# A change to a kernel

A Trainium2 kernel in raw Bass. Each change is traced through the code before it is run; then its result is given, and at the end why.

## The inputs

From the reference program:

~~~python
kernel_name = 'mk_decoder_postln_d1_seqx_r4_013bb0'
~~~

The reference program's inputs, by name, type and shape:

~~~text
x: float32 [4, 1024, 256]
ctx_1024: float32 [4, 77, 256]
mask_Bx1x1xS2_ik0: int32 [4, 1, 1, 77]
L0_attn_qkv_w: float32 [768, 256]
L0_attn_proj_w: float32 [256, 256]
L0_attn_proj_b: float32 [256]
L0_attn_slopes: float32 [16]
L0_xattn_Wq: float32 [256, 256]
L0_xattn_bq: float32 [256]
L0_xattn_Wk: float32 [256, 256]
L0_xattn_bk: float32 [256]
L0_xattn_Wv: float32 [256, 256]
L0_xattn_bv: float32 [256]
L0_xattn_Wo: float32 [256, 256]
L0_xattn_bo: float32 [256]
L0_ffn_rw1: float32 [256, 1024]
L0_ffn_rb1: float32 [1024]
L0_ffn_rw2: float32 [1024, 8]
L0_ffn_rb2: float32 [8]
L0_ffn_ew1: float32 [8, 256, 1024]
L0_ffn_eb1: float32 [8, 1024]
L0_ffn_ew2: float32 [8, 1024, 256]
L0_ffn_eb2: float32 [8, 256]
~~~

## The kernel

This version passes the check below. Parts that the changes do not touch are left out, as marked.

~~~python
import numpy as np
import concourse.bass as bass
from concourse import mybir
from contextlib import ExitStack
F32 = mybir.dt.float32
F32R = mybir.dt.float32r
BF16 = mybir.dt.bfloat16
I32 = mybir.dt.int32
U32 = mybir.dt.uint32
ALU = mybir.AluOpType
ACT = mybir.ActivationFunctionType
AX = mybir.AxisListType
P = 128
B, S, C = 4, 1024, 256
T = B * S
TT = T // P
H, D = 16, 16
CK = C // P
CH = 512
TPC = CH // P
HG = 4
NG = B * H // HG
KT = S // P
VW = D + 1
class Scope:
    def __init__(self, nc, stage):
        self.nc, self.stage, self.ctx = nc, stage, ExitStack()
    def __enter__(self):
        self.ctx.__enter__()
        return self
    def __exit__(self, *a):
        return self.ctx.__exit__(*a)
    def sb(self, name, shape, dt):
        return self.ctx.enter_context(self.nc.sbuf_tensor(f"{self.stage}_{name}", shape, dt))
    def pb(self, name, shape=(P, 512), dt=F32):
        return self.ctx.enter_context(self.nc.psum_tensor(f"{self.stage}_{name}", list(shape), dt))
    def sem(self, name):
        return self.ctx.enter_context(self.nc.semaphore(f"{self.stage}_{name}"))
    def block(self):
        return self.ctx.enter_context(self.nc.Block())
# ... lines 41 to 45 left out
def load_stacks(sp, io, g, qs, ks, stack_in):
    for part, qk, tile, row in ((0, 0, qs, 0), (0, 0, qs, 16), (1, 0, qs, 32), (0, 1, ks, 0), (1, 1, ks, 16), (0, 1, ks, 32)):
        src = io["qk_scr"][bass.ds(g.n, 1), part, qk].rearrange("o (h d) t -> (o d) h t", d=D)
        sp.dma_start(tile[row:row + D, :, :].bitcast(F32), src).then_inc(stack_in, 16)
    for part in range(2):
        src = io["bias_scr"][part].rearrange("(h r) t -> r h t", r=16)[:, bass.ds((g.n % HG) * HG, HG), :]
        sp.dma_start(ks[ROW_BIAS + 16 * part:ROW_BIAS + 16 * part + 16, :, :].bitcast(F32), src).then_inc(stack_in, 16)
ROW_BIAS, ROW_MAX, ROWS = 64, 96, P
def fill_rows(eng, qs, ks, q_rows):
    eng.memset(ks[ROW_MAX:ROW_MAX + 2, :, :].bitcast(F32), 1.0)
    for h in range(HG):
        ins = eng.tensor_copy(qs[ROW_BIAS:ROW_MAX, h, :], q_rows[ROW_BIAS:ROW_MAX, :])
    return ins
def stage_qkv(nc, io, keep):
    with Scope(nc, "qkv") as s:
        x_all = s.sb("x_all", [P, CK, T], F32)
        w = s.sb("w", [P, CK, 3 * C], F32)
        w_hi = s.sb("w_hi", [P, CK, 3 * C], F32R)
        w_lo = s.sb("w_lo", [P, CK, 3 * C], F32R)
# ... lines 65 to 80 stand in the diff
        t_ps = [s.pb(f"t_ps{k}") for k in range(4)]
        w_in = s.sem("w_in")
        x_in = [s.sem(f"x_in{c}") for c in range(2)]
        const_in = s.sem("const_in")
        bias_in = s.sem("bias_in")
# ... lines 86 to 90 left out
        v_done = s.sem("v_done")
        y_done = s.sem("y_done")
        t_done = s.sem("t_done")
# ... lines 94 to 99 stand in the diff
        rows_done = s.sem("rows_done")
        block = s.block()
        @block.sync
        def _(sp):
            for c in range(2):
                sp.sem_inc(out_done[c], 256)
            sp.dma_start(w[:, :, :], io["wqkvT"].rearrange("(c p) n -> p c n", p=P)).then_inc(w_in, 16)
# ... lines 107 to 112 stand in the diff
                    n0 = half * (T // 2) + q * (T // 4)
# ... lines 114 to 134 stand in the diff
            sp.wait_ge(rows_done, 2)
            load_stacks(sp, io, Group.of(0), keep["q_stack"], keep["k_stack"], keep["stack_in"])
            for c in range(2):
                sp.wait_ge(out_done[c], 256 * B + 256)
        @block.gpsimd
        def _(pool):
# ... lines 141 to 146 stand in the diff
                    pool.wait_ge(t_done, 8 * i + m + 1)
                    pool.tensor_tensor(y[m % 2][:, :], y_cos[m % 2][:, :], y_sin[m % 2][:, :], ALU.add).then_inc(y_done, 1)
        @block.scalar
        def _(act):
            act.sem_inc(v_done, 2)
# ... lines 152 to 157 stand in the diff
                        act.wait_ge(x_in[half], 32)
                    act.wait_ge(qkv_done, 8 * i + 4 * c + 4)
                    nc.scalar.activation(x_hi[c][:, :, :], x_all[:, :, bass.ds(i * (2 * CH) + c * CH, CH)],
                                         ACT.Copy).then_inc(xhi_done, 1)
                for m in range(8):
                    act.wait_ge(qkv_done, 8 * i + m + 1 + 8)
                    v_out = keep["v"][:, bass.ds(4 * i, 4), m, :].rearrange("p g (h e) -> p g h e", e=VW)
                    nc.scalar.activation(v_out[:, :, :, 0:D], v_ps[m % 2][:, 0:C].rearrange("p (g h d) -> p g h d", g=4, d=D),
                                         ACT.Copy).then_inc(v_done, 1)
                    if m in (4, 7):
                        c = 0 if m == 4 else 1
# ... lines 169 to 195 stand in the diff
                    nc.vector.tensor_tensor(x_lo[c][:, :, :], x_all[:, :, bass.ds(i * (2 * CH) + c * CH, CH)],
                                            x_hi[c][:, :, :].bitcast(F32), ALU.subtract).then_inc(xlo_done, 1)
                for m in range(8):
                    dve.wait_ge(qkv_done, 8 * i + m + 1 + 8)
                    dve.wait_ge(y_done, 8 * i + m + 1)
                    qk = qk_ps[m % 2][:, :].rearrange("p (k h d) -> p k h d", k=2, h=H)
                    swapped = qk_ps[m % 2][:, :].rearrange("p (k h s e) -> p k h s e", k=2, h=H, s=2)[:, :, :, ::-1, :]
                    cos = rope[:, m, 0, :, :].unsqueeze(2).to_broadcast([P, 2, H, D])
                    nc.vector.tensor_tensor(y_cos[m % 2][:, :].rearrange("p (k h d) -> p k h d", k=2, h=H), qk, cos, ALU.mult)
                    for k in range(2):
                        sin = rope[:, m, 1, k, :].rearrange("p (s e) -> p s e", s=2).unsqueeze(1).to_broadcast([P, H, 2, D // 2])
                        ins = nc.vector.tensor_tensor(
                            y_sin[m % 2][:, k * C:(k + 1) * C].rearrange("p (h s e) -> p h s e", h=H, s=2),
                            swapped[:, k], sin, ALU.mult)
                    ins.then_inc(rope_done, 1)
                    if m in (4, 7):
# ... lines 212 to 225 stand in the diff
                    pe.wait_ge(tlo_done, 2 * i + m // 4 + 1)
                for k in range(4):
                    ins = nc.tensor.transpose(t_ps[k][:, (m % 4) * P:(m % 4 + 1) * P], y[m % 2][:, k * P:(k + 1) * P], ident[:, :])
# ... lines 229 to 284 left out
class Place:
    def __init__(self, g, what):
# ... lines 287 to 291 left out
        else:
            short = len(PROLOGUE) + len(FIRST) - len(MIDDLE)
            at, bank0 = short + len(MIDDLE) * n, short + len(MIDDLE) * g.buf
            order = LAST if isinstance(n, int) and n == NG - 1 else MIDDLE
# ... lines 296 to 300 left out
def stage_attention(nc, io, keep):
    with Scope(nc, "att") as s:
        qs = [keep["q_stack"]] + [s.sb(f"q_stack{i}", [P, HG, S], F32R) for i in (1, 2)]
# ... lines 304 to 319 stand in the diff
        neg_top = s.sb("neg_top", [P, 2, HG * 4], F32R)
        neg_top_t = [s.sb(f"neg_top_t{i}", [32, P], F32R) for i in range(2)]
        acc_sb = [s.sb(f"acc_sb{i}", [P, CH], F32) for i in range(2)]
        recip = s.sb("recip", [P, 4, HG], F32)
        att = [s.sb(f"att{i}", [P, 4, HG, D], F32) for i in range(2)]
# ... lines 325 to 332 stand in the diff
        score_done = s.sem("score_done")
        diag_done = s.sem("diag_done")
# ... lines 335 to 341 left out
        top_step = s.sem("top_step")
        top_ready = s.sem("top_ready")
# ... lines 344 to 350 stand in the diff
            sp.wait_ge(ring_free, place.at + 1 + RING)
            sp.dma_start(io["top_scr"][half], neg_top_t[half][:, :].bitcast(F32)).then_inc(top_out[half], 16)
            sp.wait_ge(top_out[half], 16 * g.n + 32)
            sp.dma_start(qs[g.buf][ROW_MAX:ROW_MAX + 2, :, half * CH:(half + 1) * CH].bitcast(F32),
# ... lines 355 to 359 left out
        @block.sync
        def _(sp):
# ... lines 362 to 371 stand in the diff
            def window(g, with_max, has_last):
                if has_last:
                    sp.wait_ge(score_done, TILES * g.n)
                if not isinstance(g.n, int) or g.n < NG - 2:
# ... lines 376 to 378 left out
                    load_stacks(sp, io, new, qs[new.buf], ks[new.buf], stack_in[new.buf])
# ... lines 380 to 386 left out
            last = Group.of(NG - 1)
            store_att(sp, last, 1, Place(last, ("acc", "end")))
            for c in range(2):
                sp.wait_ge(att_out[c], 16 * NG + 16)
        @block.gpsimd
        def _(pool):
            for i in range(3):
                pool.memset(vg[i][:, :, :], 0.0)
            for i in (1, 2):
# ... lines 396 to 398 left out
                fill_rows(pool, qs[i], ks[i], keep["q_rows"]).then_inc(pool_prep, 1)
# ... lines 400 to 405 left out
            def take_v(g):
                dst = vg[g.buf][:, :, 0:HG * VW].unsqueeze(1)
                pool.tensor_copy(dst, keep["v"][:, bass.ds(g.n, 1), :, :]).then_inc(v_ready, 1)
# ... lines 409 to 417 left out
        def _(act):
            act.sem_inc(exp_done, 4)
            act.sem_inc(acc_done, 1)
            def copy_acc(g, c):
                act.wait_ge(pv_done, STEPS * g.n + KT * (c + 1) + 2)
                nc.scalar.activation(acc_sb[c][:, :], a_ps[:, :], ACT.Copy).then_inc(acc_done, 1)
            def window(g, with_max, has_last):
                for st in range(STEPS):
                    c, kt = divmod(st, KT)
# ... lines 427 to 439 left out
            windows(act, window)
            copy_acc(Group.of(NG - 1), 1)
# ... lines 442 to 466 stand in the diff
                nc.vector.tensor_reduce(row_max[half][:, v // 2, v % 2:v % 2 + 1], ring[place.bank][:, :], AX.X, ALU.max).then_inc(ring_free, 1)
# ... lines 468 to 476 stand in the diff
                dve.wait_ge(ring_full, place.at + 1)
                dve.wait_ge(top_out[half], 16 * g.n + 16)
                nc.vector.tensor_copy(neg_top_t[half][:, :], ring[place.bank][0:32, 0:P]).then_inc(ring_free, 1)
            def normalise(g, c, place):
# ... lines 481 to 485 left out
                nc.vector.tensor_tensor(att[c][:, :, :, :], sums[:, :, :, 0:D],
                                        recip[:, :, :].unsqueeze(3).to_broadcast([P, 4, HG, D]), ALU.mult).then_inc(ring_free, 1)
# ... lines 488 to 495 left out
            def window(g, with_max, has_last):
                for st in range(STEPS):
                    c, kt = divmod(st, KT)
                    for h in range(HG):
                        if kt // 4 == c and h % 2 == 0:
                            dve.wait_ge(score_done, TILES * g.n + 4 * st + h + 1)
                            d = s_ps[h][:, (kt % 4) * P:(kt % 4 + 1) * P]
                            slope = slope8[:, bass.ds((g.n % HG) * HG + h, 1)]
                            nc.vector.scalar_tensor_tensor(d, min_mat[:, :], slope, d, ALU.mult, ALU.add).then_inc(diag_done, 1)
# ... lines 505 to 516 left out
            windows(dve, window)
            last = Group.of(NG - 1)
            normalise(last, 1, Place(last, ("acc", "end")))
# ... lines 520 to 526 stand in the diff
                qt, kk = half * 4 + v // 2, v % 2
                pe.wait_ge(ring_free, place.at + 1)
                diag = qt // 4 == kk
                out = ring[place.bank]
                ins = nc.tensor.matmul(out[:, :], qs[g.buf][0:ROW_MAX, h, qt * P:(qt + 1) * P],
                                       ks[g.buf][0:ROW_MAX, h, kk * CH:(kk + 1) * CH], start=True, stop=not diag)
                if diag:
                    ins = nc.tensor.matmul(out[:, (qt % 4) * P:(qt % 4 + 1) * P], min_bf[:, :],
                                           slope_eye[:, 0, bass.ds((g.n % HG) * HG + h, 1), :].rearrange("p o q -> p (o q)"),
                                           start=False, stop=True)
                ins.then_inc(ring_full, 1)
            def transpose_top(g, half, place):
                pe.wait_ge(top_ready, 2 * g.n + half + 1)
                pe.wait_ge(ring_free, place.at + 1)
                nc.tensor.transpose(ring[place.bank][0:32, 0:P], neg_top[:, :, :].rearrange("p a b -> p (a b)").bitcast(F32),
                                    ident[:, :]).then_inc(ring_full, 1)
            def values(g, st):
                c, kt = divmod(st, KT)
# ... lines 545 to 560 left out
            pe.wait_ge(stack_in[0], 128)
# ... lines 562 to 565 left out
            def window(g, with_max, has_last):
                if with_max:
                    n = g.plus(1)
                    pe.wait_ge(stack_in[n.buf], 128 * n.lap + 128)
# ... lines 570 to 601 left out
class Norm:
# ... lines 603 to 609 left out
        self.half = s.sb("half", [P, TPC, 1], F32)
        self.step = s.sem("norm_step")
        self.root_done = s.sem("root_done")
    def apply(self, dve, n, x, out):
# ... lines 614 to 626 left out
        nc.vector.scalar_tensor_tensor(self.half[:, :, :], self.inv[:, :, :], -0.5, self.var[:, :, :], ALU.mult, ALU.mult).then_inc(self.step, 1)
        dve.wait_ge(self.step, at + 5)
        nc.vector.tensor_tensor(self.half[:, :, :], self.half[:, :, :], self.inv[:, :, :], ALU.mult).then_inc(self.step, 1)
        dve.wait_ge(self.step, at + 6)
        nc.vector.scalar_tensor_tensor(self.inv[:, :, :], self.half[:, :, :], 1.5, self.inv[:, :, :], ALU.add, ALU.mult).then_inc(self.step, 1)
# ... lines 632 to 638 left out
def stage_self_out(nc, io):
    with Scope(nc, "so") as s:
# ... lines 641 to 645 left out
        ident = s.sb("ident", [P, P], F32)
# ... lines 647 to 658 left out
        t_ps = s.pb("t_ps", (P, CK, CH))
# ... lines 660 to 662 left out
        const_in = s.sem("const_in")
        w_split = s.sem("w_split")
        in_done = [s.sem(f"in_done{i}") for i in range(2)]
        t_done, t_hi, t_lo = s.sem("t_done"), s.sem("t_hi"), s.sem("t_lo")
# ... lines 667 to 671 left out
        out_done = [s.sem(f"out_done{i}") for i in range(2)]
        block = s.block()
        @block.sync
        def _(sp):
            for j, name in enumerate(("projT", "wqT")):
                sp.dma_start(w_raw[:, j], io[name].rearrange("(c p) n -> p c n", p=P)).then_inc(const_in, 16)
            sp.dma_start(ident[:, :], io["ident"]).then_inc(const_in, 16)
            sp.dma_start(proj_b[:, :], io["proj_b"].partition_broadcast(P)).then_inc(const_in, 16)
            sp.dma_start(bq[:, :], io["bq2"]).then_inc(const_in, 16)
            for c in range(2):
                sp.sem_inc(out_done[c], 48)
# ... lines 683 to 690 left out
            def store(i, c):
                n = 2 * i + c
                sp.wait_ge(x1_done, n + 1 + 2)
                sp.dma_start(io["x1_scr"].rearrange("(n t p) e -> n p t e", p=P, t=TPC)[n], x1[c][:, :, :]).then_inc(out_done[c], 16)
                sp.wait_ge(q_lo_done, n + 1 + 2)
                for part, tile in ((0, q_hi[c]), (1, q_lo[c])):
                    sp.dma_start(io["q2_scr"][n, part].rearrange("k p t -> p k t"), tile[:, :, :].bitcast(F32)).then_inc(out_done[c], 16)
# ... lines 698 to 706 left out
            for c in range(2):
                sp.wait_ge(out_done[c], 48 * B + 48)
# ... lines 709 to 717 left out
        def _(act):
            act.sem_inc(t_hi, 1)
            act.sem_inc(x1_hi_done, 1)
            act.wait_ge(const_in, 80)
            nc.scalar.activation(w_hi[:, :, :, :], w_raw[:, :, :, :], ACT.Copy).then_inc(w_split, 1)
            with act.Fori(0, B) as i:
                def split_att(c):
# ... lines 725 to 727 left out
                    nc.scalar.activation(a_hi[c][:, :, :], t_ps[:, :, :], ACT.Copy).then_inc(t_hi, 1)
                def split_x1(c):
# ... lines 730 to 732 left out
                    nc.scalar.activation(x1_hi[c][:, :, :], t1_ps[:, :, :], ACT.Copy).then_inc(x1_hi_done, 1)
                def split_q(c):
                    n = 2 * i + c
                    act.wait_ge(q_sum_done, n + 1 + 1)
                    act.wait_ge(out_done[c], 48 * i + 48)
                    nc.scalar.activation(q_hi[c][:, :, :], q_sum[c][:, :, :], ACT.Copy).then_inc(q_hi_done, 1)
# ... lines 739 to 747 left out
        def _(dve):
            dve.sem_inc(t_lo, 1)
# ... lines 750 to 755 left out
            nc.vector.tensor_tensor(w_lo[:, :, :, :], w_raw[:, :, :, :], w_hi[:, :, :, :].bitcast(F32), ALU.subtract).then_inc(w_split, 1)
            with dve.Fori(0, B) as i:
                def split_att(c):
                    dve.wait_ge(t_hi, 2 * i + c + 1 + 1)
                    nc.vector.tensor_tensor(a_lo[c][:, :, :], t_ps[:, :, :], a_hi[c][:, :, :].bitcast(F32), ALU.subtract).then_inc(t_lo, 1)
                def normalise(c):
# ... lines 762 to 766 left out
                    dve.wait_ge(out_done[c], 48 * i + 48)
                    norm.apply(dve, n, res[c], x1[c]).then_inc(x1_done, 1)
                def split_x1(c):
                    dve.wait_ge(x1_hi_done, 2 * i + c + 1 + 1)
                    nc.vector.tensor_tensor(x1_lo[c][:, :, :], t1_ps[:, :, :], x1_hi[c][:, :, :].bitcast(F32), ALU.subtract).then_inc(x1_lo_done, 1)
# ... lines 772 to 777 left out
                def split_q(c):
                    n = 2 * i + c
                    dve.wait_ge(q_hi_done, n + 1)
                    nc.vector.tensor_tensor(q_lo[c][:, :, :], q_sum[c][:, :, :], q_hi[c][:, :, :].bitcast(F32), ALU.subtract).then_inc(q_lo_done, 1)
# ... lines 782 to 792 left out
        def _(pe):
# ... lines 794 to 802 left out
            with pe.Fori(0, B) as i:
                def transpose_att(c):
                    pe.wait_ge(in_done[c], 80 * i + 80)
                    pe.wait_ge(t_lo, 2 * i + c + 1)
                    transpose(i, c, att[c], t_ps).then_inc(t_done, 1)
                def project(c):
                    n = 2 * i + c
                    pe.wait_ge(t_lo, n + 1 + 1)
# ... lines 811 to 844 left out
def stage_cross(nc, io):
    with Scope(nc, "cr") as s:
# ... lines 847 to 869 left out
        ident = s.sb("ident", [P, P], F32)
# ... lines 871 to 875 left out
        top = [s.sb(f"top{i}", [P, H], F32) for i in range(2)]
# ... lines 877 to 884 left out
        t_ps = s.pb("t_ps", (P, HG, 512))
        ctx_in, const_in = s.sem("ctx_in"), s.sem("const_in")
        hi_done, lo_done = s.sem("hi_done"), s.sem("lo_done")
        k_done, v_done = s.sem("k_done"), s.sem("v_done")
        prep = s.sem("prep")
# ... lines 890 to 905 left out
        out_done = [s.sem(f"out_done{c}") for c in range(2)]
        block = s.block()
        @block.sync
        def _(sp):
# ... lines 910 to 913 left out
            sp.dma_start(bv[:, :], io["bv"].partition_broadcast(P)).then_inc(const_in, 16)
            sp.dma_start(head_of[:, :], io["head_of"]).then_inc(const_in, 16)
            sp.dma_start(ident[:, :], io["ident"]).then_inc(const_in, 16)
            sp.dma_start(bo[:, :], io["bo"].partition_broadcast(P)).then_inc(const_in, 16)
# ... lines 918 to 920 left out
            for c in range(2):
                sp.sem_inc(out_done[c], 16)
            with sp.Fori(0, B) as i:
                for c in range(2):
# ... lines 925 to 927 left out
                    for part in range(2):
                        sp.dma_start(q[c][part][:, :, :].bitcast(F32), io["q2_scr"][n, part].rearrange("k p t -> p k t")).then_inc(in_done[c], 16)
                    sp.dma_start(x1[c][:, :, :], io["x1_scr"].rearrange("(n t p) e -> n p t e", p=P, t=TPC)[n]).then_inc(in_done[c], 16)
                for c in range(2):
                    n = 2 * i + c
                    sp.wait_ge(x2_done, n + 1)
                    sp.dma_start(io["x2_scr"].rearrange("(n t p) e -> n p t e", p=P, t=TPC)[n], x2[c][:, :, :]).then_inc(out_done[c], 16)
            for c in range(2):
                sp.wait_ge(out_done[c], 16 * B + 16)
        @block.gpsimd
        def _(pool):
            pool.sem_inc(w_done, 2)
            pool.wait_ge(prep, 20)
            with pool.Fori(0, B) as i:
# ... lines 942 to 946 left out
                for m in range(8):
                    pool.wait_ge(rec_done, 8 * i + m + 1)
                    pool.wait_ge(t_done, 8 * i + m + 1)
                    pool.tensor_tensor(w[:, :, :], e[m % 2][:, :, :], rec[m % 2][:, :].unsqueeze(2).to_broadcast([P, H, L]), ALU.mult).then_inc(w_done, 1)
        @block.scalar
        def _(act):
            act.wait_ge(ctx_in, 48)
            nc.scalar.activation(ctx_hi[:, :, :], ctx[:, :, :], ACT.Copy).then_inc(hi_done, 1)
            nc.scalar.activation(kv_hi[:, :, :, :], kv_raw[:, :, :, :], ACT.Copy).then_inc(hi_done, 1)
            act.wait_ge(const_in, 128)
            nc.scalar.activation(wo_hi[:, :, :], wo_raw[:, :, :], ACT.Copy).then_inc(hi_done, 1)
            with act.Fori(0, B) as i:
# ... lines 959 to 961 left out
                def copy_t(m):
# ... lines 963 to 965 left out
                    nc.scalar.activation(w_t[:, :, (m % 4) * P:(m % 4 + 1) * P].rearrange("p (g h) q -> p g h q", g=HG),
                                         t_ps[0:L, :, :].rearrange("p g (h q) -> p g h q", h=HG), ACT.Copy).then_inc(wt_done, 1)
                def split_o(c):
                    act.wait_ge(pv_done, 2 * i + c + 1 + 1)
                    act.wait_ge(r_done, 2 * i + c + 1)
                    nc.scalar.activation(o_hi[:, :, :], t_ps[:, :, :], ACT.Copy).then_inc(o_hi_done, 1)
# ... lines 972 to 984 left out
        def _(dve):
            nc.vector.memset(v_all[:, :, :], 0.0)
            nc.vector.memset(mask_w[:, :, :, :].bitcast(F32), 0.0)
            nc.vector.memset(mask_sel[:, :].bitcast(F32), 0.0).then_inc(prep, 1)
            dve.wait_ge(prep, 1)
# ... lines 990 to 994 left out
            nc.vector.tensor_tensor(kv_lo[:, :, :, :], kv_raw[:, :, :, :], kv_hi[:, :, :, :].bitcast(F32), ALU.subtract).then_inc(lo_done, 1)
# ... lines 996 to 998 left out
            ins.then_inc(prep, 1)
            dve.wait_ge(prep, 2)
            for row in (0, 32):
                ins = nc.vector.tensor_scalar(mask_f[row:row + 1, :], mask_f[row:row + 1, :], NEG, None, ALU.mult)
            ins.then_inc(prep, 1)
            dve.wait_ge(prep, 3)
# ... lines 1005 to 1008 left out
            ins.then_inc(prep, 1)
            dve.wait_ge(prep, 4)
            nc.vector.tensor_tensor(mask_w[32:33, :, :, :], on_heads(32), mask_w[32:33, :, :, :].bitcast(F32), ALU.subtract).then_inc(prep, 1)
# ... lines 1012 to 1014 left out
            ins.then_inc(prep, 1)
            dve.wait_ge(prep, 6)
            nc.vector.tensor_copy(k_hi[:, :, :].bitcast(F32R), k_sum[:, :, :]).then_inc(prep, 1)
            dve.wait_ge(prep, 7)
            nc.vector.tensor_tensor(k_lo[:, :, :], k_sum[:, :, :], k_hi[:, :, :], ALU.subtract).then_inc(prep, 1)
# ... lines 1020 to 1145 left out
E = 8
# ... lines 1147 to 1152 left out
def stage_router(nc, io, keep):
    with Scope(nc, "ro") as s:
        ident = s.sb("ident", [P, P], F32)
# ... lines 1156 to 1166 left out
        part = s.sb("part", [P, TPC, E], F32)
# ... lines 1168 to 1170 left out
        t_ps = s.pb("t_ps", (P, CK, CH))
# ... lines 1172 to 1174 left out
        const_in = s.sem("const_in")
# ... lines 1176 to 1299 left out
def stage_dispatch(nc, io, keep):
    with Scope(nc, "di") as s:
        before = s.sb("before", [P, P], F32)
# ... lines 1303 to 1321 left out
        const_in = s.sem("const_in")
# ... lines 1323 to 1332 left out
        def _(sp):
            sp.dma_start(before[:, :], io["before"]).then_inc(const_in, 16)
            sp.dma_start(iota[:, :], io["iota"].partition_broadcast(P)).then_inc(const_in, 16)
# ... lines 1336 to 1362 left out
        def _(dve):
# ... lines 1364 to 1369 left out
            nc.vector.tensor_tensor(diff[:, :], keep["value"][:, :, 1], keep["value"][:, :, 0], ALU.subtract).then_inc(diff_done, 1)
# ... lines 1371 to 1406 left out
def stage_experts(nc, io, keep):
    with Scope(nc, "ex") as s:
        ident = s.sb("ident", [P, P], F32)
# ... lines 1410 to 1424 left out
        t_ps = s.pb("t_ps", (P, CK, CH))
        h_ps = [s.pb(f"h_ps{i}") for i in range(2)]
        y_ps = [s.pb(f"y_ps{i}") for i in range(4)]
        const_in = s.sem("const_in")
# ... lines 1429 to 1435 left out
        out_done = [s.sem(f"out_done{c}") for c in range(2)]
        block = s.block()
        @block.sync
        def _(sp):
            sp.dma_start(ident[:, :], io["ident"]).then_inc(const_in, 16)
            sp.dma_start(b1[:, :, :], io["eb1"]).then_inc(const_in, 16)
            for c in range(2):
                sp.sem_inc(out_done[c], 16)
# ... lines 1444 to 1447 left out
            def load_weights(e, par):
                sp.dma_start(w1_raw[:, :, :], io["ew1"].rearrange("e (c p) n -> e p c n", p=P)[e]).then_inc(w_in, 16)
                sp.dma_start(w2_raw[:, :, :], io["ew2"].rearrange("e (m p) n -> e p m n", p=P)[e]).then_inc(w_in, 16)
                sp.dma_start(b2[par][:, :], io["eb2"][e].partition_broadcast(P)).then_inc(w_in, 16)
            load_weights(0, 0)
            def expert(e, par, last):
# ... lines 1454 to 1457 left out
                for c in range(2):
# ... lines 1459 to 1462 left out
                    if c == 1 or not (isinstance(e, int) and e == 0):
                        hh = h - 1
                        sp.wait_ge(biased, 4 * hh + 4 + 4)
                        sp.dma_start(y_v[hh], y[(c + 1) % 2][:, :, :]).then_inc(out_done[(c + 1) % 2], 16)
# ... lines 1467 to 1472 left out
            sp.dma_start(y_v[2 * E - 1], y[1][:, :, :]).then_inc(out_done[1], 16)
            for c in range(2):
                sp.wait_ge(out_done[c], 16 * E + 16)
        @block.scalar
        def _(act):
            act.sem_inc(relu_done, 2)
            act.wait_ge(const_in, 32)
            def split_weights(e, par):
# ... lines 1481 to 1483 left out
                nc.scalar.activation(w1_hi[par][:, :, :], w1_raw[:, :, :], ACT.Copy).then_inc(w_hi_done, 1)
                nc.scalar.activation(w2_hi[par][:, :, :], w2_raw[:, :, :], ACT.Copy).then_inc(w_hi_done, 1)
            def split_x(h, c):
                act.wait_ge(t_done, h + 1)
                act.wait_ge(h_done, 8 * h + 8)
                nc.scalar.activation(x_hi[c][:, :, :], t_ps[:, :, :], ACT.Copy).then_inc(x_hi_done, 1)
# ... lines 1490 to 1511 left out
        def _(dve):
            dve.sem_inc(h_lo_done, 2)
            dve.sem_inc(biased, 4)
            def split_weights(e, par):
                for j, (raw, hi, lo) in enumerate(((w1_raw, w1_hi, w1_lo), (w2_raw, w2_hi, w2_lo))):
                    dve.wait_ge(w_hi_done, 2 * e + j + 1)
                    nc.vector.tensor_tensor(lo[par][:, :, :], raw[:, :, :], hi[par][:, :, :].bitcast(F32), ALU.subtract).then_inc(w_lo_done, 1)
            def split_x(h, c):
                dve.wait_ge(x_hi_done, h + 1)
                nc.vector.tensor_tensor(x_lo[c][:, :, :], t_ps[:, :, :], x_hi[c][:, :, :].bitcast(F32), ALU.subtract).then_inc(x_lo_done, 1)
            def split_hidden(h, c, m):
# ... lines 1523 to 1527 left out
                nc.vector.tensor_tensor(h_lo[c][:, m, :], hid[m % 2][:, :], h_hi[c][:, m, :].bitcast(F32), ALU.subtract).then_inc(h_lo_done, 1)
            def bias_y(h, e, c, par, t):
                if t == 0:
                    dve.wait_ge(out_done[c], 16 * e + 16)
# ... lines 1532 to 1605 left out
def stage_combine(nc, io, keep):
    with Scope(nc, "co") as s:
# ... lines 1608 to 1618 left out
        out_done = [s.sem(f"out_done{c}") for c in range(2)]
        block = s.block()
        @block.sync
        def _(sp):
            for c in range(2):
                sp.sem_inc(out_done[c], 16)
            with sp.Fori(0, B) as i:
# ... lines 1626 to 1628 left out
                for c in range(2):
                    sp.wait_ge(norm_done, 2 * i + c + 1 + 2)
                    sp.dma_start(chunk_rows(io["out"], 2 * i + c), out[c][:, :, :]).then_inc(out_done[c], 16)
            for c in range(2):
                sp.wait_ge(out_done[c], 16 * B + 16)
        @block.gpsimd
        def _(pool):
            def gather(n, c):
                pool.wait_ge(norm_done, n + 1)
                pool.tensor_copy(get_now[c][:, :], keep["get"][:, bass.ds(2 * TPC * n, 2 * TPC)])
                pool.tensor_copy(share_now[c][:, :], keep["share"][:, bass.ds(2 * TPC * n, 2 * TPC)]).then_inc(now_done, 1)
# ... lines 1640 to 1655 left out
        def _(dve):
            dve.sem_inc(norm_done, 2)
            with dve.Fori(0, B) as i:
                for c in range(2):
# ... lines 1660 to 1669 left out
                    dve.wait_ge(out_done[c], 16 * i + 16)
                    norm.apply(dve, n, x2[c], out[c]).then_inc(norm_done, 1)
def consts():
# ... lines 1673 to 1686 left out
    q_rows = np.concatenate([one, one * (k[None, :] % P)], 0)
# ... lines 1688 to 1735 left out
def build(nc, io, upto=9):
    nc.disable_value_cache = True
    def scratch(name, shape):
        io[name] = nc.dram_tensor(name, shape, F32, kind="Internal").ap()
    scratch("qk_scr", [NG, 2, 2, HG * D, S])
    scratch("bias_scr", [2, H * 16, S])
    scratch("top_scr", [2, 32, P])
    scratch("att_scr", [NG, P, KT, HG * D])
    scratch("x1_scr", [T, C])
    scratch("q2_scr", [T // CH, 2, CK, P, CH])
    scratch("x2_scr", [T, C])
    scratch("rows_scr", [SLOTS, C])
# ... lines 1748 to 1757 stand in the diff
        if upto >= 3:
            stage_self_out(nc, io)
        if upto >= 4:
            stage_cross(nc, io)
        if upto >= 5:
            with nc.sbuf_tensor("keep_value", [P, TT, 2], F32) as value, nc.sbuf_tensor("keep_expert", [P, TT, 2], F32) as expert, \
                    nc.sbuf_tensor("keep_get", [P, TT * 2], U32) as get, nc.sbuf_tensor("keep_share", [P, TT * 2], F32) as share:
                keep = {"value": value, "expert": expert, "get": get, "share": share}
                if upto >= 5:
                    stage_router(nc, io, keep)
                if upto >= 6:
                    stage_dispatch(nc, io, keep)
                if upto >= 7:
                    stage_experts(nc, io, keep)
                if upto >= 8:
                    stage_combine(nc, io, keep)
# ... lines 1774 to 1779 left out
    io = {name: nc.dram_tensor(name, a.shape, mybir.dt.from_np(a.dtype), kind="ExternalInput").ap() for name, a in arrays.items()}
# ... lines 1781 to 1784 left out
~~~

## The check

Each version is built for the chip and then run in the instruction-level simulator with its race detector on. The run must end, and the outputs must be finite and agree with the reference within bounds. A version can fail by a data race, a semaphore race, a deadlock, NaN or inf, wrong values, a read of memory that it has not written, or a refusal by the build. The simulator fills memory that was never written with NaN and refuses most reads of bytes that still belong to an earlier tile. The race detector takes semaphore waits and drains, with what follows from them, as order. Queue order serves between TensorE's matmuls and transposes, except in the row-tile case below; on another engine it does not order a compute instruction's write after an earlier compute instruction's read, whatever the distance. It also counts as data races, when nothing orders them, two engines on one PSUM bank and 32-partition quadrant, reads included; two matmuls from different row tiles of one tiling mode into one bank and quadrant; and two Pool instructions in which different Q7 cores both read or both write the same 16 partitions, the cores being counted from each operand's start partition. A wait on an engine's compute instruction covers its earlier compute instructions. Most reads of SBUF or PSUM bytes last written under another tensor's name are refused, padding included.

## Change 1, to the kernel above

~~~diff
--- before.py
+++ after.py
@@ -65,16 +65,19 @@
         x_hi = [s.sb(f"x_hi{i}", [P, CK, CH], F32R) for i in range(2)]
         x_lo = [s.sb(f"x_lo{i}", [P, CK, CH], F32R) for i in range(2)]
         rope = s.sb("rope", [P, KT, 2, 2, D], F32)
-        ident = s.sb("ident", [P, P], F32)
+        ident, min_mat, slope8, slope_eye = keep["ident"], keep["min_mat"], keep["slope8"], keep["slope_eye"]
+        min_t = s.sb("min_t", [P, P], F32)
+        slope_bf = s.sb("slope_bf", [P, 3, H], BF16)
+        slope_left = s.sb("slope_left", [P, 3, H], F32)
+        slope_parts = s.sb("slope_parts", [P, 3, H], F32)
         y_cos = [s.sb(f"y_cos{i}", [P, 2 * C], F32) for i in range(2)]
         y_sin = [s.sb(f"y_sin{i}", [P, 2 * C], F32) for i in range(2)]
         y = [s.sb(f"y{i}", [P, 2 * C], F32) for i in range(2)]
-        t_hi = [[s.sb(f"t_hi{i}{k}", [P, CH], F32R) for k in range(4)] for i in range(2)]
-        t_lo = [[s.sb(f"t_lo{i}{k}", [P, CH], F32R) for k in range(4)] for i in range(2)]
+        t_hi = [s.sb(f"t_hi{i}", [P, 4, CH], F32R) for i in range(2)]
+        t_lo = [s.sb(f"t_lo{i}", [P, 4, CH], F32R) for i in range(2)]
         btab = s.sb("btab", [P, S], F32)
         bval = s.sb("bval", [P, S], F32)
-        b_hi = [s.sb(f"b_hi{i}", [P, S], F32R) for i in range(2)]
-        b_lo = [s.sb(f"b_lo{i}", [P, S], F32R) for i in range(2)]
+        b_hi, b_lo = [[t[1][:, 2 * i:2 * i + 2, :].rearrange("p a t -> p (a t)") for i in range(2)] for t in (t_hi, t_lo)]
         slope = s.sb("slope", [P, 2], F32)
         qk_ps = [s.pb(f"qk_ps{i}") for i in range(2)]
         v_ps = [s.pb(f"v_ps{i}") for i in range(2)]
@@ -94,6 +97,7 @@
         thi_done = s.sem("thi_done")
         tlo_done = s.sem("tlo_done")
         out_done = [s.sem(f"out_done{i}") for i in range(2)]
+        slope_step = s.sem("slope_step")
         bstep = s.sem("bstep")
         bout = s.sem("bout")
         vones = s.sem("vones")
@@ -107,6 +111,10 @@
             sp.dma_start(btab[:, :], io["bias_tab"]).then_inc(bias_in, 16)
             sp.dma_start(slope[:, :], io["slope_rep"]).then_inc(bias_in, 16)
             sp.dma_start(keep["q_rows"][ROW_BIAS:ROW_MAX, :], io["q_rows"]).then_inc(bias_in, 16)
+            sp.dma_start(slope8[:, :], io["slopes"].partition_broadcast(P)).then_inc(bias_in, 16)
+            sp.dma_start(ident[:, :], io["ident"]).then_inc(bias_in, 16)
+            sp.dma_start(min_mat[:, :], io["min_mat"]).then_inc(bias_in, 16)
+            sp.dma_start(min_t[:, :], io["min_t"]).then_inc(bias_in, 16)
             xt = io["xT"].rearrange("(c p) t -> p c t", p=P)
             for half in range(2):
                 for q in range(2):
@@ -114,21 +122,20 @@
                     sp.dma_start(x_all[:, :, n0:n0 + T // 4], xt[:, :, n0:n0 + T // 4]).then_inc(x_in[half], 16)
                 if half == 0:
                     sp.dma_start(rope[:, :, :, :, :], io["rope"]).then_inc(const_in, 16)
-                    sp.dma_start(ident[:, :], io["ident"]).then_inc(const_in, 16)
             for half in range(2):
                 sp.wait_ge(bstep, 3 * half + 3)
                 for part, tile in ((0, b_hi[half]), (1, b_lo[half])):
-                    sp.dma_start(io["bias_scr"][part, half * P:(half + 1) * P, :], tile[:, :].bitcast(F32)).then_inc(bout, 16)
+                    sp.dma_start(io["bias_scr"][part, half * P:(half + 1) * P, :], tile.bitcast(F32)).then_inc(bout, 16)
             with sp.Fori(0, B) as i:
                 for c in range(2):
                     sp.wait_ge(thi_done, 2 * i + c + 1)
                     sp.wait_ge(tlo_done, 2 * i + c + 2)
                     for k in range(4):
-                        for part, tile in ((0, t_hi[c][k]), (1, t_lo[c][k])):
+                        for part, tile in ((0, t_hi[c][:, k, :]), (1, t_lo[c][:, k, :])):
                             for r in range(2):
                                 g = i * 4 + 2 * (k % 2) + r
                                 sp.dma_start(io["qk_scr"][g, part, k // 2, :, c * CH:(c + 1) * CH],
-                                             tile[64 * r:64 * r + 64, :].bitcast(F32)).then_inc(out_done[c], 16)
+                                             tile[64 * r:64 * r + 64].bitcast(F32)).then_inc(out_done[c], 16)
             for c in range(2):
                 sp.wait_ge(out_done[c], 512)
             sp.wait_ge(bout, 64)
@@ -141,6 +148,10 @@
             pool.sem_inc(y_done, 2)
             pool.memset(keep["v"][:, :, :, :], 1.0).then_inc(vones, 1)
             pool.memset(keep["k_stack"][:, :, :].bitcast(F32), 0.0).then_inc(vones, 1)
+            pool.wait_ge(slope_step, 7)
+            for part in range(3):
+                for h in range(H):
+                    pool.tensor_scalar(slope_eye[:, part, h, :], ident[:, :], slope_parts[:, part, h:h + 1], None, ALU.mult)
             with pool.Fori(0, B) as i:
                 for m in range(8):
                     pool.wait_ge(rope_done, 8 * i + m + 1 + 2)
@@ -152,6 +163,7 @@
             act.wait_ge(w_in, 16)
             nc.scalar.activation(w_hi[:, :, :], w[:, :, :], ACT.Copy).then_inc(w_split, 1)
             act.wait_ge(vones, 1)
+            act.wait_ge(bout, 64)
             with act.Fori(0, B) as i:
                 for c in range(2):
                     for half in range(2):
@@ -169,27 +181,39 @@
                         act.wait_ge(t_done, 8 * i + 4 * c + 4 + 2)
                         act.wait_ge(out_done[c], 256 * i + 256)
                         for k in range(4):
-                            ins = nc.scalar.activation(t_hi[c][k][:, :], t_ps[k][:, :], ACT.Copy)
+                            ins = nc.scalar.activation(t_hi[c][:, k, :], t_ps[k][:, :], ACT.Copy)
                         ins.then_inc(thi_done, 1)
         @block.vector
         def _(dve):
             dve.sem_inc(rope_done, 2)
             dve.sem_inc(tlo_done, 1)
             nc.vector.memset(keep["q_stack"][:, :, :].bitcast(F32), 0.0).then_inc(rows_done, 1)
-            dve.wait_ge(bias_in, 48)
+            dve.wait_ge(bias_in, 112)
             for half in range(2):
                 nc.vector.tensor_scalar(bval[:, :], btab[:, :], slope[:, half:half + 1], 8.0, ALU.mult, ALU.mult).then_inc(bstep, 1)
                 dve.wait_ge(bstep, 3 * half + 1)
-                nc.vector.tensor_copy(b_hi[half][:, :], bval[:, :]).then_inc(bstep, 1)
+                nc.vector.tensor_copy(b_hi[half], bval[:, :]).then_inc(bstep, 1)
                 dve.wait_ge(bstep, 3 * half + 2)
-                nc.vector.tensor_tensor(b_lo[half][:, :], bval[:, :], b_hi[half][:, :].bitcast(F32), ALU.subtract).then_inc(bstep, 1)
+                nc.vector.tensor_tensor(b_lo[half], bval[:, :], b_hi[half].bitcast(F32), ALU.subtract).then_inc(bstep, 1)
                 dve.wait_ge(bstep, 3 * half + 3)
+            nc.vector.tensor_copy(keep["min_bf"][:, :], min_mat[:, :])
+            nc.vector.tensor_copy(keep["min_t_bf"][:, :], min_t[:, :])
+            nc.vector.tensor_scalar(slope8[:, :], slope8[:, :], 8.0, None, ALU.mult).then_inc(slope_step, 1)
+            dve.wait_ge(slope_step, 1)
+            for part in range(3):
+                left = slope_left[:, part, :] if part else slope8[:, :]
+                nc.vector.tensor_copy(slope_bf[:, part, :], left).then_inc(slope_step, 1)
+                dve.wait_ge(slope_step, 2 * part + 2)
+                if part < 2:
+                    nc.vector.tensor_tensor(slope_left[:, part + 1, :], left, slope_bf[:, part, :], ALU.subtract).then_inc(slope_step, 1)
+                    dve.wait_ge(slope_step, 2 * part + 3)
+            nc.vector.tensor_copy(slope_parts[:, :, :], slope_bf[:, :, :]).then_inc(slope_step, 1)
             dve.wait_ge(rows_done, 1)
             dve.wait_ge(vones, 2)
             fill_rows(nc.vector, keep["q_stack"], keep["k_stack"], keep["q_rows"]).then_inc(rows_done, 1)
             dve.wait_ge(w_split, 1)
             nc.vector.tensor_tensor(w_lo[:, :, :], w[:, :, :], w_hi[:, :, :].bitcast(F32), ALU.subtract).then_inc(w_split, 1)
-            dve.wait_ge(const_in, 32)
+            dve.wait_ge(const_in, 16)
             with dve.Fori(0, B) as i:
                 for c in range(2):
                     dve.wait_ge(xhi_done, 2 * i + c + 1)
@@ -212,14 +236,14 @@
                         c = 0 if m == 4 else 1
                         dve.wait_ge(thi_done, 2 * i + c + 1)
                         for k in range(4):
-                            ins = nc.vector.tensor_tensor(t_lo[c][k][:, :], t_ps[k][:, :], t_hi[c][k][:, :].bitcast(F32), ALU.subtract)
+                            ins = nc.vector.tensor_tensor(t_lo[c][:, k, :], t_ps[k][:, :], t_hi[c][:, k, :].bitcast(F32), ALU.subtract)
                         ins.then_inc(tlo_done, 1)
         @block.tensor
         def _(pe):
             pe.sem_inc(qkv_done, 8)
             pe.sem_inc(t_done, 2)
             pe.wait_ge(w_split, 2)
-            pe.wait_ge(const_in, 32)
+            pe.wait_ge(bias_in, 112)
             def transposes(i, m):
                 pe.wait_ge(y_done, 8 * i + m + 1 + 2)
                 if m % 4 == 0:
@@ -304,16 +328,8 @@
         ks = [keep["k_stack"]] + [s.sb(f"k_stack{i}", [P, HG, S], F32R) for i in (1, 2)]
         vg = [s.sb(f"v_group{i}", [P, KT, HG * VW + 32 - VW + 1], F32) for i in range(3)]
         w_exp = [[s.sb(f"w_exp{i}{h}", [P, CH], F32) for h in range(HG)] for i in range(2)]
-        min_mat = s.sb("min_mat", [P, P], F32)
-        min_t = s.sb("min_t", [P, P], F32)
-        min_bf = s.sb("min_bf", [P, P], BF16)
-        min_t_bf = s.sb("min_t_bf", [P, P], BF16)
-        slope_bf = s.sb("slope_bf", [P, 3, H], BF16)
-        slope_left = s.sb("slope_left", [P, 3, H], F32)
-        slope_parts = s.sb("slope_parts", [P, 3, H], F32)
-        ident = s.sb("ident", [P, P], F32)
-        slope8 = s.sb("slope8", [P, H], F32)
-        slope_eye = s.sb("slope_eye", [P, 3, H, P], BF16)
+        ident, min_mat, min_bf, min_t_bf = keep["ident"], keep["min_mat"], keep["min_bf"], keep["min_t_bf"]
+        slope8, slope_eye = keep["slope8"], keep["slope_eye"]
         zeros = s.sb("zeros", [P, 8 * C], F32)
         row_max = [s.sb(f"row_max{i}", [P, HG * 4, 2], F32) for i in range(2)]
         top = s.sb("top", [P, HG * 4], F32)
@@ -325,8 +341,6 @@
         s_ps = [s.pb(f"s_ps{h}") for h in range(HG)]
         ring = [s.pb(f"ring{i}") for i in range(3)]
         a_ps = s.pb("a_ps")
-        const_in = s.sem("const_in")
-        prep = s.sem("prep")
         stack_in = [keep["stack_in"]] + [s.sem(f"stack_in{i}") for i in (1, 2)]
         top_in = [s.sem(f"top_in{i}") for i in range(2)]
         top_out = [s.sem(f"top_out{i}") for i in range(2)]
@@ -344,7 +358,6 @@
         top_copied = s.sem("top_copied")
         v_ready = s.sem("v_ready")
         pool_prep = s.sem("pool_prep")
-        slope_step = s.sem("slope_step")
         zeroed = s.sem("zeroed")
         block = s.block()
         def move_top(sp, g, half, place):
@@ -362,10 +375,6 @@
             for half in range(2):
                 sp.sem_inc(top_out[half], 16)
                 sp.sem_inc(att_out[half], 16)
-            sp.dma_start(min_mat[:, :], io["min_mat"]).then_inc(const_in, 16)
-            sp.dma_start(ident[:, :], io["ident"]).then_inc(const_in, 16)
-            sp.dma_start(slope8[:, :], io["slopes"].partition_broadcast(P)).then_inc(const_in, 16)
-            sp.dma_start(min_t[:, :], io["min_t"]).then_inc(const_in, 16)
             sp.wait_ge(pool_prep, 2)
             load_stacks(sp, io, Group.of(1), qs[1], ks[1], stack_in[1])
             move_top(sp, Group.of(0), 0, Place(None, ("top", 0)))
@@ -442,25 +451,6 @@
         @block.vector
         def _(dve):
             dve.sem_inc(ring_free, RING)
-            dve.wait_ge(const_in, 64)
-            nc.vector.tensor_copy(min_bf[:, :], min_mat[:, :])
-            nc.vector.tensor_copy(min_t_bf[:, :], min_t[:, :])
-            nc.vector.tensor_scalar(slope8[:, :], slope8[:, :], 8.0, None, ALU.mult).then_inc(top_step, 1)
-            dve.wait_ge(top_step, 1)
-            for part in range(3):
-                nc.vector.tensor_copy(slope_bf[:, part, :], slope_left[:, part, :] if part else slope8[:, :]).then_inc(slope_step, 1)
-                dve.wait_ge(slope_step, 2 * part + 1)
-                if part < 2:
-                    nc.vector.tensor_tensor(slope_left[:, part + 1, :], slope_left[:, part, :] if part else slope8[:, :],
-                                            slope_bf[:, part, :], ALU.subtract).then_inc(slope_step, 1)
-                    dve.wait_ge(slope_step, 2 * part + 2)
-            nc.vector.tensor_copy(slope_parts[:, :, :], slope_bf[:, :, :]).then_inc(slope_step, 1)
-            dve.wait_ge(slope_step, 6)
-            for part in range(3):
-                for h in range(H):
-                    ins = nc.vector.tensor_scalar(slope_eye[:, part, h, :], ident[:, :], slope_parts[:, part, h:h + 1], None, ALU.mult)
-            ins.then_inc(prep, 1)
-            dve.wait_ge(top_step, 1)
             def maxima(g, u, place):
                 dve.wait_ge(ring_full, place.at + 1)
                 half, v = divmod(u, 32)
@@ -468,9 +458,9 @@
             def top_parts(g, half, place):
                 dve.wait_ge(ring_free, place.at + 1 + RING)
                 nc.vector.tensor_reduce(top[:, :], row_max[half][:, :, :], AX.X, ALU.max).then_inc(top_step, 1)
-                dve.wait_ge(top_step, 1 + 4 * g.n + 2 * half + 1)
+                dve.wait_ge(top_step, 4 * g.n + 2 * half + 1)
                 nc.vector.tensor_scalar(neg_top[:, 0, :], top[:, :], -1.0, None, ALU.mult).then_inc(top_step, 1)
-                dve.wait_ge(top_step, 1 + 4 * g.n + 2 * half + 2)
+                dve.wait_ge(top_step, 4 * g.n + 2 * half + 2)
                 nc.vector.scalar_tensor_tensor(neg_top[:, 1, :], top[:, :], -1.0, neg_top[:, 0, :].bitcast(F32),
                                                ALU.mult, ALU.subtract).then_inc(top_ready, 1)
             def copy_top(g, half, place):
@@ -520,7 +510,6 @@
         @block.tensor
         def _(pe):
             pe.sem_inc(pv_done, 2)
-            pe.wait_ge(prep, 1)
             def max_scores(g, u, place):
                 half, v = divmod(u, 32)
                 h, v = divmod(v, 8)
@@ -1748,10 +1737,13 @@
     scratch("y_scr", [SLOTS, C])
     with nc.semaphore("apart") as apart:
         io["apart"] = apart
-        with nc.sbuf_tensor("keep_v", [P, NG, KT, HG * VW], F32) as v, nc.sbuf_tensor("q_stack0", [P, HG, S], F32R) as q_stack, \
-                nc.sbuf_tensor("k_stack0", [P, HG, S], F32R) as k_stack, nc.sbuf_tensor("keep_q_rows", [P, S], F32) as q_rows, \
-                nc.semaphore("stack_in0") as stack_in:
-            keep = {"v": v, "q_stack": q_stack, "k_stack": k_stack, "q_rows": q_rows, "stack_in": stack_in}
+        with Scope(nc, "keep") as k:
+            keep = {"v": k.sb("v", [P, NG, KT, HG * VW], F32), "q_stack": k.sb("q_stack", [P, HG, S], F32R),
+                    "k_stack": k.sb("k_stack", [P, HG, S], F32R), "q_rows": k.sb("q_rows", [P, S], F32),
+                    "ident": k.sb("ident", [P, P], F32), "min_mat": k.sb("min_mat", [P, P], F32),
+                    "min_bf": k.sb("min_bf", [P, P], BF16), "min_t_bf": k.sb("min_t_bf", [P, P], BF16),
+                    "slope8": k.sb("slope8", [P, H], F32), "slope_eye": k.sb("slope_eye", [P, 3, H, P], BF16),
+                    "stack_in": k.sem("stack_in")}
             stage_qkv(nc, io, keep)
             if upto >= 2:
                 stage_attention(nc, io, keep)
~~~

### Trace

1. Hunks in order.
 - qkv buffers: `ident`, `min_mat`, `slope8`, `slope_eye` now come from `keep`. `min_t`, `slope_bf`, `slope_left`, `slope_parts` are new. `t_hi`/`t_lo` become `[P, 4, CH]` tensors. `b_hi`/`b_lo` become views of `t_hi[1]`/`t_lo[1]`.
 - New semaphore `slope_step` in qkv.
 - SP: four more DMAs on `bias_in`; the `ident` DMA leaves `const_in`; new slicing in the stores.
 - Pool: waits `slope_step` 7, then 48 `tensor_scalar` into `slope_eye`.
 - ACT: new wait on `bout` 64; new `t_hi` indices.
 - DVE: `bias_in` 112, slope chain, `const_in` 16, new `t_lo` indices.
 - PE: waits `bias_in` 112 instead of `const_in` 32.
 - Attention: the same constants, their DMAs, `const_in`, `prep`, `slope_step` and DVE preparation go; the `top_step` offset of 1 goes; PE's `prep` wait goes.
 - build: a `Scope` named keep holds the kept tensors and `stack_in`.

2. Space. Per partition, qkv loses `ident` (512) and four b tensors (16384). It gains `min_t` 512, `slope_bf` 96, two of 192, and in keep 512 + 512 + 256 + 256 + 64 + 12288. That is 16896 lost against 14880 gained, so the stage shrinks by 2016 bytes. Attention only moves its constants into keep and drops the temporaries. Semaphores fall by two in attention and rise by one in qkv. No shortage follows.

3. `bias_in` count. SP issues `btab`, `slope`, `q_rows`, `slope8`, `ident`, `min_mat`, `min_t`: 7 × 16 = 112. DVE and PE both wait for 112, the complete sum. The Trainium skill's DMA page says that an intermediate value does not tell which bytes have landed; here only the full total is awaited, so no partial fill can satisfy it. `const_in` keeps `rope` alone, 16, and DVE waits 16. The only printed reader that needs `rope` is DVE.

4. Do the aliased views line up? `t[1][:, 2 * i:2 * i + 2, :]` is two rows of 512 fp32, contiguous, so `p (a t)` is `[P, 1024]` with unit step, matching `bval`. Half 0 takes k = 0, 1 and half 1 takes k = 2, 3; they do not overlap. The stored `tile.bitcast(F32)` is `[128, 1024]`, as the destination slice. In the loop `t_hi[c][:, k, :]` sliced `[64 * r:64 * r + 64]` is `[64, 512]`, matching the 64 rows of `qk_scr`. Shapes agree.

5. Can ACT overwrite `t_hi[1]` before the bias stores read it? SP's four stores give `bout` 4 × 16 = 64, and ACT has `act.wait_ge(bout, 64)` before its loop. DVE writes `t_lo[1]` only after `thi_done`: for i = 0, c = 1 it waits 2, an increment that ACT makes after the `bout` wait. DVE's earlier writes of the views are behind `bstep` 3 and 6, which it awaited itself and SP awaited before storing half 0 and half 1. The reuse is ordered on every path.

6. Does the new ACT wait close a cycle? `bout` needs `bstep` 3 and 6 from DVE, which needs only `bias_in` 112 and its own steps. SP issues all those DMAs before it waits on `bstep`. ACT signals `w_split` before the `bout` wait, so DVE's later `w_split` 1 is met. Pool makes both `vones` increments before waiting on `slope_step`. DVE reaches `slope_step` 7 before it waits on `vones` 2. No cycle.

7. Slope chain by hand. The scaling of `slope8` gives 1, awaited. Part 0: copy gives 2, wait `2 * 0 + 2` = 2; subtract gives 3, wait 3. Part 1: copy 4, wait 4; subtract 5, wait 5. Part 2: copy 6, wait 6; no subtract. The copy to `slope_parts` gives 7, which Pool awaits. `left` is `slope8` for part 0 and `slope_left[:, 1]`, `[:, 2]` after, each written one step earlier. Slot 0 of `slope_left` is never read. Values equal the old ones, with the factor 8 applied once.

8. Pool's new products. `ident` is fp32 in SBUF, the pointer scalar `[P, 1]` is fp32 in SBUF, the output is bf16 in SBUF. No PSUM is touched, which the GPSIMD page of the Trainium skill forbids. `ident` arrived by `bias_in` 112, which DVE awaited before `slope_step` 7. All 48 outputs are distinct columns and all operands start at partition 0, so core k keeps its own 16 partitions and no cross-core clash arises. The products are bf16 parts times 0 or 1, hence exact.

9. Who orders `slope_eye`, `min_bf`, `min_t_bf` before PE in attention, with `prep` gone? The 48 products precede Pool's additions, each of which increments `y_done`; PE's `transposes` wait on `y_done`, and that wait covers earlier Pool instructions. DVE's copies precede increments of `rope_done`, which Pool awaits before those additions. So PE is ordered after both writers. `min_mat` and `slope8` are read in attention by DVE, which awaited `bias_in` 112 and `slope_step` 1. `ident` is read by PE, which awaited 112.

10. Did `prep` also hold PE back from PSUM banks still read in qkv? PE has `pe.wait_ge(stack_in[0], 128)`. Those loads are issued by SP after `thi_done` 2·3 + 1 + 1 = 8 and `tlo_done` 2·3 + 1 + 2 = 9, with initial 1 plus 8, so all ACT and DVE reads of qkv banks are complete. `ring_free` still starts at RING. The lost wait had a second cover.

11. `top_step` renumbering. Per half two increments. g.n = 0: half 0 waits 1 and 2, half 1 waits 3 and 4 minus the `top_ready` step, i.e. 3 and 4. g.n = 1 starts at 5 = 4 + 0 + 1. At g.n = 15, half 1, the waits are 63 and 64, and 16 × 4 = 64 increments exist. The removed initial increment and the removed offset agree.

12. Names. All kept tensors are used through the same handle in both stages, so no byte is read under another name. `min_t` has no printed reader in attention outside the removed lines; other lines there are left out and are not judged.

13. Weighing. Every count, alias and moved write closed. The riskiest new access is ACT's write of `t_hi[1]` over the bias parts, closed by `act.wait_ge(bout, 64)`; next is PE's read of `slope_eye`, closed through `y_done`. The forecast is that the version passes.

Verdict before the run: it passes the check (chance of passing: 88 in 100).

### Result

The version passed the check.

## Why change 1 passed

A near version was refused by the build:

~~~text
AssertionError: ran out of SBUF while allocating tensor qkv_b_hi0 (dt.float32r[128, 1024]); need 4096B, have 3392B (base=225952, top=229344)
  line 1774, in kernel: build(nc, io)
  line 1747, in build: stage_qkv(nc, io, keep)
  line 80, in stage_qkv: b_hi = [s.sb(f"b_hi{i}", [P, S], F32R) for i in range(2)]
  line 34, in sb: return self.ctx.enter_context(self.nc.sbuf_tensor(f"{self.stage}_{name}", shape, dt))
~~~

From that version to this one (the hunks that bear on the fault; 3 others are left out):

~~~diff
--- before.py
+++ after.py
@@ -74,10 +74,9 @@
         y_sin = [s.sb(f"y_sin{i}", [P, 2 * C], F32) for i in range(2)]
         y = [s.sb(f"y{i}", [P, 2 * C], F32) for i in range(2)]
-        t_hi = [[s.sb(f"t_hi{i}{k}", [P, CH], F32R) for k in range(4)] for i in range(2)]
-        t_lo = [[s.sb(f"t_lo{i}{k}", [P, CH], F32R) for k in range(4)] for i in range(2)]
+        t_hi = [s.sb(f"t_hi{i}", [P, 4, CH], F32R) for i in range(2)]
+        t_lo = [s.sb(f"t_lo{i}", [P, 4, CH], F32R) for i in range(2)]
         btab = s.sb("btab", [P, S], F32)
         bval = s.sb("bval", [P, S], F32)
-        b_hi = [s.sb(f"b_hi{i}", [P, S], F32R) for i in range(2)]
-        b_lo = [s.sb(f"b_lo{i}", [P, S], F32R) for i in range(2)]
+        b_hi, b_lo = [[t[1][:, 2 * i:2 * i + 2, :].rearrange("p a t -> p (a t)") for i in range(2)] for t in (t_hi, t_lo)]
         slope = s.sb("slope", [P, 2], F32)
         qk_ps = [s.pb(f"qk_ps{i}") for i in range(2)]
@@ -127,5 +126,5 @@
                 sp.wait_ge(bstep, 3 * half + 3)
                 for part, tile in ((0, b_hi[half]), (1, b_lo[half])):
-                    sp.dma_start(io["bias_scr"][part, half * P:(half + 1) * P, :], tile[:, :].bitcast(F32)).then_inc(bout, 16)
+                    sp.dma_start(io["bias_scr"][part, half * P:(half + 1) * P, :], tile.bitcast(F32)).then_inc(bout, 16)
             with sp.Fori(0, B) as i:
                 for c in range(2):
@@ -165,4 +164,5 @@
             nc.scalar.activation(w_hi[:, :, :], w[:, :, :], ACT.Copy).then_inc(w_split, 1)
             act.wait_ge(vones, 1)
+            act.wait_ge(bout, 64)
             with act.Fori(0, B) as i:
                 for c in range(2):
@@ -193,7 +193,7 @@
                 nc.vector.tensor_scalar(bval[:, :], btab[:, :], slope[:, half:half + 1], 8.0, ALU.mult, ALU.mult).then_inc(bstep, 1)
                 dve.wait_ge(bstep, 3 * half + 1)
-                nc.vector.tensor_copy(b_hi[half][:, :], bval[:, :]).then_inc(bstep, 1)
+                nc.vector.tensor_copy(b_hi[half], bval[:, :]).then_inc(bstep, 1)
                 dve.wait_ge(bstep, 3 * half + 2)
-                nc.vector.tensor_tensor(b_lo[half][:, :], bval[:, :], b_hi[half][:, :].bitcast(F32), ALU.subtract).then_inc(bstep, 1)
+                nc.vector.tensor_tensor(b_lo[half], bval[:, :], b_hi[half].bitcast(F32), ALU.subtract).then_inc(bstep, 1)
                 dve.wait_ge(bstep, 3 * half + 3)
             nc.vector.tensor_copy(keep["min_bf"][:, :], min_mat[:, :])
~~~

The easiest place to break was SBUF space in `stage_qkv`. `keep` now holds `slope_eye` (12288 bytes per partition), two fp32 and two bf16 `[P, P]` constants and `slope8` alongside qkv's own tensors. The near version kept `b_hi` and `b_lo` as four `[P, S]` tensors and was refused at the first: `need 4096B, have 3392B`. The four need 16384 bytes.

This version allocates none of them: `b_hi, b_lo` are views of `t_hi[1]` and `t_lo[1]`. At base 225952 only `slope`, 8 bytes of data, still follows of the printed tensors. The limit is the message's `top=229344`; that each name costs its own bytes follows from the code.

The sharing creates a new hazard. Bias parts must reach `bias_scr` before the loop writes `t_hi[1]`. SP's four stores raise `bout` to 64, and `act.wait_ge(bout, 64)` stands before ACT's loop. DVE's writes of `t_lo[1]` wait on `thi_done` 2, raised after it. The Trainium skill's DMA page says only the full increment shows that a transfer has finished, and 64 is the full sum. The sharing without that wait was not run; a race is likely there.

On a chip. No chip run of this version is shown, and a pass in the simulator leaves that open.

The trace in hindsight. The forecast was right. Step 2 decided the space: 16896 bytes lost against 14880 gained, 2016 fewer, recounted and correct. Step 5 decided the sharing, with `act.wait_ge(bout, 64)`.

One slip, without effect: step 2 says "Semaphores fall by two in attention"; the diff removes three there, `const_in`, `prep` and `slope_step`.

The other counts hold: 112 on `bias_in`, 7 on `slope_step`, 64 as the last `top_step` wait, 8 and 9 on `thi_done` and `tlo_done`. The pass settles, for the simulator, step 12's doubt about readers in left-out lines.

To carry over. When constants move into a longer-lived scope, recount the bytes of the stage that now holds them together with its own tensors; where views of later buffers pay for it, find the wait for the views' last reader before the first new write.
